# A change to a kernel

A Trainium2 kernel in Tile. Each change is traced through the code before it is run; then its result is given, and at the end why.

## The inputs

From the reference program:

~~~python
kernel_name = 'mk_adaln_d2_jaxref_r8_508d01'
~~~

The reference program's inputs, by name, type and shape:

~~~text
L0_attn_x: float32 [32, 256, 128]
L0_attn_Wq: float32 [128, 128]
L0_attn_bq: float32 [128]
L0_attn_Wk: float32 [128, 128]
L0_attn_bk: float32 [128]
L0_attn_Wv: float32 [128, 128]
L0_attn_bv: float32 [128]
L0_attn_Wo: float32 [128, 128]
L0_attn_bo: float32 [128]
L0_attn_slopes: float32 [16]
L0_ffn_router_weight: float32 [128, 16]
L0_ffn_gate_up_proj: float32 [16, 128, 128]
L0_ffn_gate_up_proj_bias: float32 [16, 128]
L0_ffn_down_proj: float32 [16, 64, 128]
L0_ffn_down_proj_bias: float32 [16, 128]
L0_c: float32 [32, 128]
L0_wmod: float32 [128, 768]
L1_attn_W_query: float32 [16, 128, 8]
L1_attn_W_key: float32 [16, 128, 8]
L1_attn_W_val: float32 [16, 128, 8]
L1_attn_W_out: float32 [16, 8, 128]
L1_ffn_router_w: float32 [16, 128]
L1_ffn_Wg: float32 [16, 128, 64]
L1_ffn_Wu: float32 [16, 128, 64]
L1_ffn_Wd: float32 [16, 64, 128]
L1_ffn_Sg: float32 [128, 256]
L1_ffn_Su: float32 [128, 256]
L1_ffn_Sd: float32 [256, 128]
L1_ffn_shared_gate_w: float32 [128, 1]
L1_c: float32 [32, 128]
L1_wmod: float32 [128, 768]
~~~

## The kernel

This version passes the check below. Parts that the changes do not touch are left out, as marked.

~~~python
import math
from contextlib import ExitStack
import concourse.bass as bass
import concourse.tile as tile
from concourse import mybir
from concourse.masks import make_identity
from concourse._compat import with_exitstack
F32 = mybir.dt.float32
U32 = mybir.dt.uint32
I32 = mybir.dt.int32
AF = mybir.ActivationFunctionType
ALU = mybir.AluOpType
AX = mybir.AxisListType
PSUM = bass.MemoryType.PSUM
B, S, D = 32, 256, 128
H, HD = 16, 8
E, FI, FS = 16, 64, 256
EPS = 1e-5
P = 128
CB = 2
CT = CB * S
NT = CT // P
NCHUNK = B // CB
NQ = S // P
G, J, R = 2, 8, 16
ST, A, W = 4, 2, 32
R_ROW, R_COL = HD, HD + 1
# ... lines 28 to 34 stand in the diff
        self.first, self.end = GROUPS[k]
        self.l = self.first // NCHUNK
        self.tokens = (self.end - self.first) * CT
        self.stride = self.tokens + P
        self.rows = E * self.stride + P
        self.tiles = 2 * self.tokens // P + E
        self.batches = self.tiles // NT
        self.gathered = self.l == 0
HR = D + 2
H_W, H_ID = D, D + 1
NOWHERE = 4 * B * S
TILES = 2 * 8 * CT // P + E
V_BQ, V_BK, V_SQ, V_SK, V_KONE, V_QONE, V_BO, V_BG, V_BU, V_SG = 0, 2, 4, 6, 8, 9, 10, 11, 19, 27
NVEC = 28
@with_exitstack
def two_layers(
# ... lines 51 to 76 left out
    wd1: bass.AP,
# ... lines 78 to 81 left out
):
    nc = tc.nc
    scale = 1.0 / math.sqrt(HD)
    const = ctx.enter_context(tc.tile_pool(name="const", bufs=1))
    def loaded(name, src, shape, eng=None):
        t = const.tile(shape, F32, tag=name, name=name)
        (eng or nc.sync).dma_start(t, src)
        return t
    xs = []
    def load_x(c):
        t = const.tile([P, NT, D], F32, tag=f"x{c}", name=f"x{c}")
        nc.sync.dma_start(t, x[c * CB : (c + 1) * CB].rearrange("b (t p) f -> p (b t) f", p=P))
        xs.append(t)
    load_x(0)
    vec = loaded("vec", vecs, [P, NVEC], nc.scalar)
    wq = [loaded("wq0", wq0, [P, G * P])]
    wk = [loaded("wk0", wk0, [P, G * P])]
# ... lines 99 to 102 left out
    groups = [Group(k) for k in range(len(GROUPS))]
    for c in range(1, NCHUNK):
        load_x(c)
    wq.append(loaded("wq1", wq1, [P, G * P]))
    wk.append(loaded("wk1", wk1, [P, G * P]))
    wv.append(loaded("wv1", wv1, [P, D]))
    wo.append(loaded("wo1", wo1, [P, D]))
    wr1g = const.tile([P, E + 1], F32, tag="wr1g", name="wr1g")
    nc.sync.dma_start(wr1g[:, :E], wr1)
    wr.append(wr1g)
    sg = loaded("sg1", sg1, [P, FS])
    su = loaded("su1", su1, [P, FS])
    sd = loaded("sd1", sd1, [P, 2, D])
    dram = ctx.enter_context(tc.tile_pool(name="dram", bufs=1, space=bass.MemoryType.DRAM))
    hs = [dram.tile([g.rows, HR], F32, tag=f"hs{g.k}", name=f"hs{g.k}") for g in groups]
    ys = [
# ... lines 119 to 121 left out
        for g in groups
    ]
    rows = [dram.tile([B, 7 * D], F32, tag=f"rows{l}", name=f"rows{l}") for l in range(2)]
    bgt = dram.tile([E, 2, FI], F32, tag="bgt", name="bgt")
    ident = const.tile([P, P], F32, tag="ident", name="ident")
    make_identity(nc, ident)
# ... lines 128 to 130 left out
    pos = passing.enter_context(tc.tile_pool(name="pass", bufs=1)).tile([P, S], F32, tag="pos", name="pos")
    nc.gpsimd.iota(pos, [[1, S]], base=0, channel_multiplier=0, allow_small_or_imprecise_dtypes=True)
    iota_e = const.tile([P, NT, E], F32, tag="iota_e", name="iota_e")
    nc.gpsimd.iota(iota_e, [[0, NT], [1, E]], base=0, channel_multiplier=0, allow_small_or_imprecise_dtypes=True)
    vaug = []
    for i in range(2):
        t = const.tile([P, NT, G * ST, A, W], F32, tag=f"vaug{i}", name=f"vaug{i}")
        nc.gpsimd.memset(t, 0.0)
        for a in range(A):
            nc.gpsimd.memset(t[:, :, :, a, a * R + HD : a * R + HD + 1], 1.0)
        vaug.append(t)
    mpad = []
    for i in range(2):
        t = const.tile([P, G, NQ, J, R], F32, tag=f"mpad{i}", name=f"mpad{i}")
        nc.gpsimd.memset(t, 0.0)
        mpad.append(t)
    bqs = const.tile([P, G], F32, tag="bqs", name="bqs")
    nc.vector.tensor_scalar(
        bqs, vec[:, V_BQ : V_BQ + G], scale, vec[:, V_QONE : V_QONE + 1], ALU.mult, ALU.add
    )
    masks = const.tile([P, A], F32, tag="masks", name="masks")
# ... lines 152 to 155 left out
    nc.vector.tensor_scalar(kones, masks, vec[:, V_KONE : V_KONE + 1], None, ALU.mult)
    chosen = const.tile([P, NCHUNK, NT, 2], F32, tag="chosen", name="chosen")
    rowed = const.tile([P, NCHUNK, 2, NT], F32, tag="rowed", name="rowed")
    kadd = const.tile([P, G, S], F32, tag="kadd", name="kadd")
    for g in range(G):
        nc.vector.tensor_scalar(
            kadd[:, g, :], pos, vec[:, V_SK + g : V_SK + g + 1], vec[:, V_BK + g : V_BK + g + 1], ALU.mult, ALU.add
# ... lines 163 to 165 left out
    part = const.tile([P, 1], F32, tag="part", name="part")
    nc.gpsimd.iota(part, [[0, 1]], base=0, channel_multiplier=1, allow_small_or_imprecise_dtypes=True)
    below = const.tile([P, P], F32, tag="below", name="below")
    nc.vector.tensor_scalar(below, pos[:, :P], part, None, ALU.is_gt)
    ebase = {}
    for s_ in sorted({g.stride for g in groups}):
        ebase[s_] = const.tile([P, NT, E], F32, tag=f"ebase{s_}", name=f"ebase{s_}")
        nc.vector.tensor_scalar(ebase[s_], iota_e, float(s_), None, ALU.mult)
    ids = const.tile([P, TILES // 2, 2], U32, tag="ids", name="ids")
    nc.gpsimd.iota(ids, [[2 * P, TILES // 2], [1, 2]], base=0, channel_multiplier=2)
    empty = const.tile([P, HR], F32, tag="empty", name="empty")
    nc.gpsimd.memset(empty, 0.0)
    nc.gpsimd.iota(empty.bitcast(U32)[:, H_ID:], [[0, 1]], base=NOWHERE, channel_multiplier=0)
    for g in groups:
        nc.sync.dma_start(hs[g.k][E * g.stride :, :], empty)
    tile0 = const.tile([E, TILES], F32, tag="tile0", name="tile0")
    nc.gpsimd.iota(tile0, [[P, TILES]], base=0, channel_multiplier=0, allow_small_or_imprecise_dtypes=True)
    upto = const.tile([E, E], F32, tag="upto", name="upto")
    nc.vector.tensor_scalar(upto, pos[:E, :E], part[:E], None, ALU.is_ge)
    nc.vector.tensor_copy(wr1g[:, E : E + 1], vec[:, V_SG : V_SG + 1])
    aT = const.tile([FI + 1, NT, P], F32, tag="aT", name="aT")
    nc.gpsimd.memset(aT[FI : FI + 1], 2.0)
    passing.close()
    mods, acts, wms = [], [], []
    with tc.tile_pool(name="mod", bufs=2) as mp, tc.tile_pool(name="modp", bufs=2, space=PSUM) as mpp:
        def finished(m, l, shape):
            for k in (1, 4):
                nc.vector.tensor_scalar(m[:, k, :], m[:, k, :], 1.0, None, ALU.add)
            for k in (2, 5):
                sgn = mp.tile(list(shape), F32, tag="sgn", name=f"sgn{l}_{k}")
                nc.vector.tensor_scalar(sgn, m[:, k, :], 0.0, 2.0, ALU.is_ge, ALU.mult)
                neg = mp.tile(list(shape), F32, tag="neg", name=f"neg{l}_{k}")
                nc.vector.tensor_scalar(neg, m[:, k, :], -1.0, 0.25, ALU.mult, ALU.max)
                mag = mp.tile(list(shape), F32, tag="mag", name=f"mag{l}_{k}")
                nc.vector.tensor_tensor(mag, m[:, k, :], neg, ALU.max)
                nc.vector.scalar_tensor_tensor(m[:, k, :], sgn, -1.0, mag, ALU.add, ALU.mult)
        for l in range(2):
# ... lines 203 to 207 left out
            nc.scalar.activation(sig, ct, AF.Tanh, scale=0.5)
            act = mp.tile([P, B], F32, tag="silu", name=f"silu{l}")
            nc.vector.tensor_scalar(sig, sig, 0.5, 0.5, ALU.mult, ALU.add)
            nc.vector.tensor_tensor(act, ct, sig, ALU.mult)
            acts.append(act)
            wms.append(wm)
# ... lines 214 to 221 left out
            mods.append(m)
        wide_ = mp.tile([P, 2, B], F32, tag="wide", name="wide")
        nc.vector.tensor_copy(wide_[:, 0, :], bvc.to_broadcast([P, B]))
        nc.vector.tensor_copy(wide_[:, 1, :], vec[:, V_BO : V_BO + 1].to_broadcast([P, B]))
        bop = mpp.tile([B, D], F32, tag="bop", name="bop")
        nc.tensor.matmul(bop, wide_[:, 0, :], wo[0], start=True, stop=False)
        nc.tensor.matmul(bop, wide_[:, 1, :], ident, start=False, stop=True)
        for l in range(2):
            ps = [mpp.tile([B, 3, D], F32, tag="rps", name=f"rps{l}_{n}") for n in range(2)]
# ... lines 231 to 238 left out
            if l == 0:
                nc.vector.tensor_tensor(r[:, 6, :], r[:, 2, :], bop, ALU.mult)
# ... lines 241 to 244 left out
        nc.tensor.transpose(bt, vec[:, V_BG : V_BG + 2 * NPAIR], ident)
        bts = mp.tile([2 * NPAIR, P], F32, tag="bts", name="bts")
        nc.scalar.copy(bts, bt)
        for n in range(2):
            for a_ in range(2):
                nc.scalar.dma_start(
                    bgt.rearrange("(q a) n i -> a n q i", a=2)[a_, n],
                    bts[n * NPAIR : (n + 1) * NPAIR, a_ * FI : (a_ + 1) * FI],
                )
    scattered = [[] for _ in groups]
    returned = [[] for _ in groups]
    def apart(ins, group, kept):
        tc.declare_no_dep(ins.ins, group=group, reason="rows of their own")
        tc.add_to_no_dep_group(group, ins.ins)
        kept.append(ins.ins)
    def behind(ins, kept):
        for k in kept:
            tc.add_manual_dep(
                ins.ins,
                k.name,
                mybir.DependencyInfo(mybir.DependencyClass.Sync, mybir.DependencyReason.DATA),
                reason="reads rows of any of them",
            )
    def per_seq(t, i):
        return t[:, i * S : (i + 1) * S]
    def of_seq(t):
        return t.rearrange("p (i n) d -> p i n d", i=CB)
    def wide_row(r):
        return r.unsqueeze(2).to_broadcast([P, CB, NT // CB, D])
# ... lines 274 to 280 stand in the diff
    small = ctx.enter_context(tc.tile_pool(name="small", bufs=2))
    expp = ctx.enter_context(tc.tile_pool(name="expp", bufs=4))
    psc = ctx.enter_context(tc.tile_pool(name="psc", bufs=1, space=PSUM))
    ppv = ctx.enter_context(tc.tile_pool(name="ppv", bufs=1, space=PSUM))
    mm = ctx.enter_context(tc.tile_pool(name="pmm", bufs=1, space=PSUM))
    pe_ = ctx.enter_context(tc.tile_pool(name="pex", bufs=1, space=PSUM))
    ctx.enter_context(
        tc.manual_schedule(engines={et.PE, et.Activation, et.DVE, et.Pool, et.SP})
    )
    qas, kas, krs, q2s, exs, pvs, cus, ctxs = {}, {}, {}, {}, {}, {}, {}, {}
    xns, hTs, cxs, ps, routes, sts, zts = {}, {}, {}, {}, {}, {}, {}
    gbs, bcs, wogs, hrows, places, slots, yts, cnts = {}, {}, {}, {}, {}, {}, {}, {}
    def unit(t):
        b, w = divmod(t, 4)
        C, w2 = divmod(b, CB * G)
        return C, w2 // G, w2 % G, w // 2, w % 2
    NU = CHUNKS * CB * G * 4
    AHEAD = 10
    def single(name):
        return mm.tile([P, CT], F32, tag="mm", name=name)
    def stats(C, ab, n):
        l, c = where(C)
        u = f"_{ab}{C}"
        if n == 0:
            st = small.tile([P, NT, 6], F32, tag=f"st{ab}", name=f"st{u}")
            mv = small.tile([P, NT, 2], F32, tag=f"mv{ab}", name=f"mv{u}")
            sts[C, ab] = st, mv
        st, mv = sts[C, ab]
        for t in range(2 * n, 2 * n + 2):
            nc.vector.bn_stats(st[:, t, :], xs[c][:, t, :])
            nc.vector.bn_aggr(mv[:, t, :], st[:, t, :])
        if n == 1:
            ve = small.tile([P, NT], F32, tag=f"ve{ab}", name=f"ve{u}")
            nc.vector.tensor_scalar(ve, mv[:, :, 1], EPS, None, ALU.add)
            sts[C, ab] = ve, mv
    def power(C, ab):
        ve, mv = sts[C, ab]
        rstd = small.tile([P, NT], F32, tag=f"rstd{ab}", name=f"rstd_{ab}{C}")
        nc.gpsimd.tensor_tensor(rstd, ve, mhalf, ALU.pow)
        sts[C, ab] = rstd, mv
    def offset(C, ab):
        rstd, mv = sts[C, ab]
        off = small.tile([P, NT], F32, tag=f"off{ab}", name=f"off_{ab}{C}")
        nc.vector.scalar_tensor_tensor(off, mv[:, :, 0], -1.0, rstd, ALU.mult, ALU.mult)
        sts[C, ab] = off, rstd
    def norm(C, ab, n):
        l, c = where(C)
        u = f"_{ab}{C}"
        if n == 0:
            xns[C, ab] = once.tile([P, NT, D], F32, tag=f"xn{ab}", name=f"xn{u}")
        off, rstd = sts[C, ab]
        for t in range(2 * n, 2 * n + 2):
            nc.scalar.activation(
                xns[C, ab][:, t, :],
                xs[c][:, t, :],
                AF.Identity,
                bias=off[:, t : t + 1],
                scale=rstd[:, t : t + 1],
            )
    def turned(xn, u):
        p = single(f"xnT{u}")
        for t in range(NT):
            nc.tensor.transpose(p[:, t * P : (t + 1) * P], xn(t), ident)
# ... lines 344 to 346 left out
    def mod_a(C):
        l, c = where(C)
        hTs[C] = once.tile([P, CT], F32, tag="hT", name=f"hT_a{C}")
        for i in range(CB):
            b = c * CB + i
            nc.scalar.activation(
                per_seq(hTs[C], i),
# ... lines 354 to 356 left out
                scale=mods[l][:, 1, b : b + 1],
            )
    def fetch_rows(C):
        l, c = where(C)
        bcs[C] = work.tile([P, CB, 3, D], F32, tag="bc", name=f"bc_{C}")
        nc.sync.dma_start(
            bcs[C].rearrange("p i k d -> p i (k d)"),
            rows[l][c * CB : (c + 1) * CB, 2 * D : 5 * D].partition_broadcast(P),
        )
        if l == 0:
            gbs[C] = once.tile([P, CB, D], F32, tag="gb", name=f"gb_{C}")
            nc.sync.dma_start(
                gbs[C], rows[l][c * CB : (c + 1) * CB, 6 * D :].partition_broadcast(P)
            )
    def add_bias(C):
        l, c = where(C)
        if l == 0:
            nc.vector.tensor_tensor(
                of_seq(xs[c]), of_seq(xs[c]), wide_row(gbs[C]), ALU.add
            )
    def gate_wo(C):
        l, c = where(C)
        wogs[C] = once.tile([P, CB, D], F32, tag="wog", name=f"wog_{C}")
        nc.gpsimd.tensor_tensor(
            wogs[C], wo[l].unsqueeze(1).to_broadcast([P, CB, D]), bcs[C][:, :, 0, :], ALU.mult
        )
    def h_rows(C):
        xn = xns[C, "b"]
        nc.gpsimd.tensor_tensor(of_seq(xn), of_seq(xn), wide_row(bcs[C][:, :, 2, :]), ALU.mult)
        hrows[C] = work.tile([P, NT, 2, HR], F32, tag="hrow", name=f"hrow_{C}")
        nc.gpsimd.tensor_tensor(
            hrows[C][:, :, 0, :D].rearrange("p (i n) d -> p i n d", i=CB),
            of_seq(xn),
            wide_row(bcs[C][:, :, 1, :]),
# ... lines 391 to 396 stand in the diff
    def turn_b(C):
        ps["tb", C] = turned(lambda t: hrows[C][:, t, 0, :D], f"_b{C}")
    def keep_h(C):
        hTs[C, "b"] = work.tile([P, CT], F32, tag="hTb", name=f"hT_b{C}")
        nc.scalar.copy(hTs[C, "b"], ps["tb", C])
    def logits(C):
        l, c = where(C)
        lp = mm.tile([P, NT, E + l], F32, tag="mm", name=f"lp_{C}")
        for t in range(NT):
            nc.tensor.matmul(
                lp[:, t, :], hTs[C, "b"][:, t * P : (t + 1) * P], wr[l], start=True, stop=True
# ... lines 408 to 414 stand in the diff
        val = small.tile([P, NT, E], F32, tag="val", name=f"val{u}")
        m8 = small.tile([P, NT, 8], F32, tag="m8", name=f"m8{u}")
        i8 = small.tile([P, NT, 8], U32, tag="i8", name=f"i8{u}")
        ix = chosen[:, c] if l == 0 else small.tile([P, NT, 2], F32, tag="ix", name=f"ix{u}")
        def two(t):
            nc.vector.max(m8[:, t, :], val[:, t, :])
            nc.vector.max_index(i8[:, t, :], m8[:, t, :], val[:, t, :])
        if l == 0:
            nc.vector.tensor_copy(val, lp)
            yield
            two(0)
            yield
            two(1)
            two(2)
            yield
            two(3)
            d = small.tile([P, NT, 2], F32, tag="d", name=f"d{u}")
            nc.vector.tensor_tensor(
                d, m8[:, :, 0:2], m8[:, :, 0:1].to_broadcast([P, NT, 2]), ALU.subtract
            )
            top = small.tile([P, NT, 2], F32, tag="top", name=f"top{u}")
            nc.scalar.activation(top, d, AF.Exp)
        else:
            lg = small.tile([P, NT, E + 1], F32, tag="lg", name=f"lg{u}")
            nc.vector.tensor_copy(lg, lp)
            yield
            mx = small.tile([P, NT, 1], F32, tag="mx", name=f"mx{u}")
            nc.vector.tensor_reduce(mx[:, :, 0], lg[:, :, :E], AX.X, ALU.max)
            df = small.tile([P, NT, E], F32, tag="df", name=f"df{u}")
            nc.vector.tensor_tensor(df, lg[:, :, :E], mx.to_broadcast([P, NT, E]), ALU.subtract)
            ex = small.tile([P, NT, E], F32, tag="exr", name=f"exr{u}")
            nc.scalar.activation(ex, df, AF.Exp)
            zt = small.tile([P, NT, 1], F32, tag="zt", name=f"zt{u}")
            nc.scalar.activation(zt, lg[:, :, E : E + 1], AF.Tanh, scale=0.5)
            yield
            zts[C] = small.tile([P, NT, 1], F32, tag="z", bufs=4, name=f"z{u}")
            nc.vector.tensor_scalar(zts[C], zt, 1.0, 0.25, ALU.add, ALU.mult)
            sm = small.tile([P, NT, 1], F32, tag="sm", name=f"sm{u}")
            nc.vector.tensor_reduce(sm[:, :, 0], ex, AX.X, ALU.add)
            nc.vector.reciprocal(sm, sm)
            nc.vector.tensor_tensor(val, ex, sm.to_broadcast([P, NT, E]), ALU.mult)
            two(0)
            yield
# ... lines 458 to 460 left out
            top = m8
        nc.vector.tensor_copy(ix, i8[:, :, 0:2])
        yield
        rs = small.tile([P, NT, 1], F32, tag="rs", name=f"rs{u}")
        nc.vector.tensor_tensor(rs, top[:, :, 0:1], top[:, :, 1:2], ALU.add)
        nc.vector.reciprocal(rs, rs)
        nc.vector.scalar_tensor_tensor(
            hrows[C][:, :, :, H_W], top[:, :, 0:2], 0.5, rs.to_broadcast([P, NT, 2]), ALU.mult, ALU.mult
        )
        oh = small.tile([P, 2, NT, E], F32, tag="oh", name=f"oh{u}")
        for n in range(2):
            nc.vector.tensor_tensor(
                oh[:, n], iota_e, ix[:, :, n : n + 1].to_broadcast([P, NT, E]), ALU.is_equal
# ... lines 474 to 479 stand in the diff
            nc.gpsimd.memset(cnt[:, 0, :], 0.0)
        else:
            nc.gpsimd.tensor_copy(cnt[:, 0, :], cnts[C - 1][:, NT, :])
        for t in range(NT):
            nc.gpsimd.tensor_tensor(cnt[:, t + 1, :], cnt[:, t, :], both[:, t, :], ALU.add)
        cnts[C] = cnt
# ... lines 486 to 502 stand in the diff
        nc.vector.tensor_reduce(sf, oh, AX.X, ALU.add)
# ... lines 504 to 509 stand in the diff
            out=hs[g.k],
            out_offset=bass.IndirectOffsetOnAxis(ap=slots[C][:, k, t : t + 1], axis=0),
            in_=hrows[C][:, t, k, :],
            in_offset=None,
            bounds_check=g.rows - 1,
# ... lines 515 to 523 stand in the diff
        return gr
    shifts, gslots = {}, {}
    def y_slots(X):
        C = X - NCHUNK
        if C < 0:
            return
        oh = small.tile([P, 2, NT, E], F32, tag="oh2", bufs=1, name=f"oh2_{C}")
        for n in range(2):
            nc.vector.tensor_tensor(
                oh[:, n],
                iota_e,
                chosen[:, C, :, n : n + 1].to_broadcast([P, NT, E]),
                ALU.is_equal,
            )
        nc.vector.tensor_tensor(
            oh,
            oh,
            shifts[group_of(C).k].unsqueeze(1).unsqueeze(1).to_broadcast([P, 2, NT, E]),
            ALU.mult,
        )
        sh = small.tile([P, 2, NT], F32, tag="sh", name=f"sh_{C}")
        nc.vector.tensor_reduce(sh, oh, AX.X, ALU.add)
        gslots[C] = small.tile([P, 2, NT], U32, tag="gslot", name=f"gslot_{C}")
        nc.vector.tensor_tensor(gslots[C], sh, rowed[:, C], ALU.add)
    def y_gather(X, k):
        C = X - NCHUNK
# ... lines 550 to 552 left out
        if k == 0:
            yts[C] = work.tile([P, NT, D], F32, tag="y", name=f"yt{C}"), gate_rows(C)
        for t in range(NT):
            ins = nc.gpsimd.indirect_dma_start(
                out=yts[C][0][:, t, :],
                out_offset=None,
                in_=ys[g.k],
                in_offset=bass.IndirectOffsetOnAxis(ap=gslots[C][:, k, t : t + 1], axis=0),
                compute_op=ALU.add if k else ALU.bypass,
            )
            if k == 0 and t == 0:
                behind(ins, returned[g.k])
            yield
# ... lines 566 to 572 stand in the diff
                ys[g.k][r0 : r0 + 2 * CT, :].rearrange("(t p k) d -> k p t d", p=P, k=2)[k],
# ... lines 574 to 583 stand in the diff
        nc.vector.tensor_tensor(of_seq(y), of_seq(y), wide_row(gr), ALU.mult)
        nc.vector.tensor_tensor(xs[c], y, xs[c], ALU.add)
    gathers = {}
    def y_load(X, n):
        if X < NCHUNK:
            return
        if n == 0:
            gathers[X] = [y_gather(X, k) for k in range(2)]
        for _ in range(2):
            next(gathers[X][n // 2])
    def y_add(X):
        if X >= NCHUNK:
            y_added(X - NCHUNK)
    def proj_q(C, g):
        l, c = where(C)
        ps["q", C, g] = single(f"qp_{C}_{g}")
        nc.tensor.matmul(
            ps["q", C, g], wq[l][:, g * P : (g + 1) * P], hTs[C], start=True, stop=True
        )
    def keep_q(C, g):
        l, c = where(C)
        if g == 0:
            qas[C] = work.tile([P, G, CT], F32, tag="qa", name=f"qa_{C}")
        to, of = qas[C][:, g, :], ps["q", C, g]
        if l == 0:
            nc.scalar.activation(to, of, AF.Identity, bias=bqs[:, g : g + 1], scale=scale)
        else:
            nc.scalar.mul(to, of, scale)
    def proj_k(C, g):
        l, c = where(C)
        ps["k", C, g] = single(f"kp_{C}_{g}")
        nc.tensor.matmul(
            ps["k", C, g], wk[l][:, g * P : (g + 1) * P], hTs[C], start=True, stop=True
        )
    def mask_k(C, g, of):
        for a in range(A):
            nc.scalar.activation(
# ... lines 621 to 624 left out
                scale=masks[:, a : a + 1],
            )
    def keep_k(C, g):
        l, c = where(C)
        if g == 0:
            kas[C] = work.tile([P, A, G, CT], F32, tag="ka", name=f"ka_{C}")
        of = ps["k", C, g]
# ... lines 632 to 634 left out
        krs[C, g] = once.tile([P, CT], F32, tag="kr", name=f"kr_{C}_{g}")
        nc.vector.tensor_tensor(
            krs[C, g].rearrange("p (i s) -> p i s", i=CB),
            of.rearrange("p (i s) -> p i s", i=CB),
            kadd[:, g : g + 1, :].to_broadcast([P, CB, S]),
            ALU.add,
        )
    def keep_k2(C, g):
        if where(C)[0] == 0:
            mask_k(C, g, krs[C, g])
    def proj_v(C):
        l, c = where(C)
        vp = mm.tile([P, NT, D], F32, tag="mm", name=f"vp_{C}")
        for t in range(NT):
            nc.tensor.matmul(
                vp[:, t, :], hTs[C][:, t * P : (t + 1) * P], wv[l], start=True, stop=True
            )
        ps["v", C] = vp
    def keep_v(C):
        for a in range(A):
            nc.scalar.copy(
                vaug[C % 2][:, :, :, a, a * R : a * R + HD],
                ps["v", C].rearrange("p t (g a d) -> p t g a d", a=A, d=HD)[:, :, :, a, :],
            )
    def copy_pv(C, i):
        cus[C, i] = once.tile([P, G, S], F32, tag="cu", name=f"cu_{C}_{i}")
        nc.scalar.copy(cus[C, i], pvs[C, i])
    def turn_pv(C, i):
        tp = mm.tile([P, NQ * G * J, R], F32, tag="mm", name=f"tp_{C}_{i}")
        for n in range(NQ):
            for g in range(G):
                m = (n * G + g) * J
                nc.tensor.transpose(
                    tp[:, m : m + J, :].rearrange("p j r -> p (j r)"),
                    cus[C, i][:, g, n * P : (n + 1) * P],
                    ident,
                )
        ps["tp", C, i] = tp
    def divide(C, i):
        tp = ps["tp", C, i]
        rec = small.tile([P, NQ * G * J, 1], F32, tag="rec", name=f"rec_{C}_{i}")
        nc.vector.reciprocal(rec, tp[:, :, HD : HD + 1])
        cx = once.tile([P, NQ * G * J, HD], F32, tag="cx", name=f"cx_{C}_{i}")
        nc.vector.tensor_tensor(cx, tp[:, :, 0:HD], rec.to_broadcast([P, NQ * G * J, HD]), ALU.mult)
        cxs[C, i] = cx
    def turn_ctx(C, i):
        ps["c", C, i] = single(f"cT_{C}_{i}")
        for n in range(NQ):
            nc.tensor.transpose(
                ps["c", C, i][:, n * P : (n + 1) * P],
                cxs[C, i][:, n * G * J : (n + 1) * G * J].rearrange("p g d -> p (g d)"),
                ident,
            )
    def keep_ctx(C, i):
        if i == 0:
            ctxs[C] = once.tile([P, CT], F32, tag="ctxT", name=f"ctxT_{C}")
        nc.scalar.copy(per_seq(ctxs[C], i), ps["c", C, i][:, :S])
    def proj_o(C):
        ps["y", C] = mm.tile([P, NT, D], F32, tag="mm", name=f"y_{C}")
        for t in range(NT):
            nc.tensor.matmul(
                ps["y", C][:, t, :],
                ctxs[C][:, t * P : (t + 1) * P],
                wogs[C][:, t * CB // NT, :],
# ... lines 699 to 714 left out
    def shift_q(C, i):
        q2 = work.tile([P, G, S], F32, tag="q2", name=f"q2_{C}_{i}")
# ... lines 717 to 777 left out
        C = t // 16 + dc
        if 0 <= C < CHUNKS:
            what(C, *rest)
    def pair(kind, name):
        return psc.tile([P, 2, NQ * S], F32, tag=f"sc{kind}", name=name)
    def maxima_parts(t):
        C, i, s, a, half = unit(t)
# ... lines 785 to 797 left out
        def after():
            to = mpad[i][:, s, :, 4 * half + a : 4 * half + a + 3 : 2, R_ROW]
# ... lines 800 to 808 left out
        C, i, s, a, half = unit(t)
# ... lines 810 to 828 left out
    def values(t, n):
        C, i, s, a, _ = unit(t)
        if s == 0 and a == 0 and n == 0:
            pvs[C, i] = ppv.tile([P, G, S], F32, tag="pv", name=f"pv_{C}_{i}")
# ... lines 833 to 841 left out
    def bank(n, name):
        return pe_.tile([P, CT], F32, tag=f"e{n}", name=name)
# ... lines 844 to 851 left out
    weights = {}
# ... lines 853 to 868 left out
        weights[l] = wgu.rearrange("p e n -> p (e n)"), wdd.rearrange("p e d -> p (e d)")
    tables = {}
    def table_jobs(g):
# ... lines 872 to 876 left out
        end = once.tile([E, 1], F32, tag="end", name=f"end{k}")
# ... lines 878 to 914 left out
        def looked_up(p):
# ... lines 916 to 923 left out
            if g.gathered:
                shifts[k] = small.tile([P, E], F32, tag="shift", name=f"shift{k}")
# ... lines 926 to 928 left out
        return [
            (f"count{k}", count, counted),
            (f"add{k}", add_up, added_up),
            (f"look{k}", look_up, looked_up),
        ]
    hl, es, bgs, xTs, gus, acs, yps, yws, pst, mids = {}, {}, {}, {}, {}, {}, {}, {}, {}, {}
    def load(g, b):
        k = g.k
        hl[k, b] = work.tile([P, NT, HR], F32, tag="hl", bufs=5, name=f"hl{k}_{b}")
        for q, v in enumerate(held(tables[k][:, 1, b * NT : (b + 1) * NT], et.SP, g.rows - P)):
            ins = nc.sync.dma_start(hl[k, b][:, q, :], hs[k][bass.ds(v, P), :])
            if b == 0 and q == 0:
                behind(ins, scattered[k])
    def load_bias(g, b):
        k = g.k
        if g.l == 0:
            bgs[k, b] = once.tile([1, NT, 2 * FI], F32, tag="bg", name=f"bg{k}_{b}")
            flat = bgt.rearrange("e n i -> (e n i)").rearrange("(o f) -> o f", o=1)
            for q, v in enumerate(held(tables[k][:, 0, b * NT : (b + 1) * NT], et.SP, (E - 1) * P)):
                nc.sync.dma_start(bgs[k, b][:, q, :], flat[:, bass.ds(v, P)])
    def turn(g, b):
        k = g.k
        es[k, b] = held(tables[k][:, 0, b * NT : (b + 1) * NT], et.PE, (E - 1) * P)
        p = bank("a", f"t{k}_{b}").rearrange("p (q n) -> p q n", q=NT)
        for q in range(NT):
            nc.tensor.transpose(p[:, q, :], hl[k, b][:, q, :D], ident)
        pst[k, b] = p
    def keep_turned(g, b):
        k = g.k
        xTs[k, b] = once.tile([P, NT, P], F32, tag="xT", name=f"xT{k}_{b}")
        nc.scalar.copy(xTs[k, b], pst[k, b])
    def up(g, b):
        k = g.k
        p = bank("a", f"gu{k}_{b}")
# ... lines 963 to 967 left out
        for q in range(NT):
            nc.tensor.matmul(
                gus[k, b][:, q, :],
                xTs[k, b][:, q, :],
                weights[g.l][0][:, bass.ds(es[k, b][q], P)],
# ... lines 973 to 975 left out
    def act_1(g, b):
        k = g.k
        gate, upv = gus[k, b][:, :, :FI], gus[k, b][:, :, FI:]
        s = once.tile([P, NT, FI], F32, tag="s", name=f"s{k}_{b}")
        a_ = once.tile([P, NT, FI], F32, tag="a", name=f"a{k}_{b}")
        acs[k, b] = a_
        if g.l == 0:
            g1 = once.tile([P, NT, FI], F32, tag="g1", name=f"g1{k}_{b}")
            nc.vector.tensor_scalar(g1, gate, LIMIT, None, ALU.min)
            nc.vector.tensor_scalar(a_, upv, LIMIT, -LIMIT, ALU.min, ALU.max)
            mids[k, b] = s, g1
        else:
            nc.scalar.activation(s, gate, AF.Tanh, scale=0.5)
            nc.vector.scalar_tensor_tensor(a_, s, 1.0, gate, ALU.add, ALU.mult)
            nc.vector.tensor_tensor(a_, upv, a_, ALU.mult)
    def act_1b(g, b):
        if g.l == 0:
            s, g1 = mids[g.k, b]
            nc.scalar.activation(s, g1, AF.Tanh, scale=ALPHA / 2)
    def act_2(g, b):
        if g.l == 0:
            k = g.k
            s, g1 = mids[k, b]
            nc.vector.scalar_tensor_tensor(g1, s, 1.0, g1, ALU.add, ALU.mult)
            nc.vector.scalar_tensor_tensor(acs[k, b], acs[k, b], 1.0, g1, ALU.add, ALU.mult)
    def turn_act(g, b):
        k = g.k
        p = bank("b", f"aT{k}_{b}").rearrange("p (q n) -> p q n", q=NT)
        for q in range(NT):
            nc.tensor.transpose(p[:FI, q, :], acs[k, b][:, q, :], ident)
        pst["a", k, b] = p
    def keep_act(g, b):
        nc.scalar.copy(aT[:FI], pst["a", g.k, b][:FI])
    def down(g, b):
        k = g.k
        kk = FI + 1 - g.l
        yps[k, b] = bank("b", f"y{k}_{b}").rearrange("p (q n) -> p q n", q=NT)
        for q in range(NT):
            nc.tensor.matmul(
                yps[k, b][:, q, :],
                aT[:kk, q, :],
                weights[g.l][1][:kk, bass.ds(es[k, b][q], P)],
# ... lines 1018 to 1020 left out
    def weigh(g, b):
        k = g.k
        yws[k, b] = work.tile([P, NT, D], F32, tag="yw", bufs=3, name=f"yw{k}_{b}")
        nc.vector.tensor_tensor(
            yws[k, b], yps[k, b], hl[k, b][:, :, H_W : H_W + 1].to_broadcast([P, NT, D]), ALU.mult
        )
    def give(g, b, q):
        k = g.k
        ins = nc.gpsimd.indirect_dma_start(
            out=ys[k],
            out_offset=bass.IndirectOffsetOnAxis(
                ap=hl[k, b].bitcast(U32)[:, q, H_ID : H_ID + 1], axis=0
            ),
            in_=yws[k, b][:, q, :],
            in_offset=None,
            bounds_check=2 * g.tokens - 1,
            oob_is_err=False,
        )
        apart(ins, f"give{k}", returned[k])
    def put(g, b):
        k = g.k
        ins = nc.sync.dma_start(
# ... lines 1043 to 1048 stand in the diff
        hT = hTs[C, "b"]
        def gate_job(n):
            def pe(p):
                nc.tensor.matmul(p, sg[:, n * P : (n + 1) * P], hT, start=True, stop=True)
            def others(p):
                sas[C, n] = a_ = work.tile([P, CT], F32, tag="sa", name=f"sa{C}_{n}")
                nc.scalar.activation(a_, p, AF.Tanh, scale=0.5)
                nc.vector.scalar_tensor_tensor(a_, a_, 1.0, p, ALU.add, ALU.mult)
            return (f"sg{C}_{n}", pe, others)
        def up_job(n):
            def pe(p):
                nc.tensor.matmul(p, su[:, n * P : (n + 1) * P], hT, start=True, stop=True)
            def others(p):
                nc.vector.tensor_tensor(sas[C, n], p, sas[C, n], ALU.mult)
                if n == 1:
                    sgr[C] = once.tile([P, CB, D], F32, tag="gb", name=f"sgr{C}")
                    nc.sync.dma_start(
                        sgr[C],
                        rows[l][c * CB : (c + 1) * CB, 5 * D : 6 * D].partition_broadcast(P),
                    )
            return (f"su{C}_{n}", pe, others)
        def down_pe(p):
            so = p.rearrange("p (t d) -> p t d", t=NT)
            for t in range(NT):
                for n in range(2):
                    nc.tensor.matmul(
                        so[:, t, :],
                        sas[C, n][:, t * P : (t + 1) * P],
                        sd[:, n, :],
# ... lines 1078 to 1080 left out
        def down_others(p):
            so = p.rearrange("p (t d) -> p t d", t=NT)
            o = work.tile([P, NT, D], F32, tag="sa", name=f"so_{C}")
            for t in range(NT):
                nc.vector.scalar_tensor_tensor(
                    o[:, t, :],
                    so[:, t, :],
                    zts[C][:, t, :],
                    sgr[C][:, t * CB // NT, :],
                    ALU.mult,
                    ALU.mult,
                )
            return lambda: nc.vector.tensor_tensor(xs[c], o, xs[c], ALU.add)
        return [gate_job(0), up_job(0), gate_job(1), up_job(1), (f"so{C}", down_pe, down_others)]
# ... lines 1095 to 1123 stand in the diff
            assert done[g.k] < 16 * (g.first + NCHUNK - 3) + 13, (g.k, done[g.k])
    last_of_0 = max(done[g.k] for g in groups if g.l == 0)
    plan(20, early, fetch_weights, 0)
    plan(last_of_0 + 1, early, fetch_weights, 1)
    def store(C):
        nc.sync.dma_start(
            out[(C - NCHUNK) * CB : (C - NCHUNK + 1) * CB].rearrange("b (t p) f -> p (b t) f", p=P),
            xs[C - NCHUNK],
        )
    END = 0
    out_from = 0
    for g in groups:
        if g.l == 0:
            continue
        out_from = max(out_from, done[g.k] + 1)
# ... lines 1139 to 1148 stand in the diff
        for n in range(2):
            stats(C, "a", n)
        power(C, "a")
        offset(C, "a")
        if C == 0:
            for n in range(2):
                norm(C, "a", n)
            turn_a(C)
            mod_a(C)
            for g_ in range(G):
                proj_k(C, g_)
                keep_k(C, g_)
                proj_q(C, g_)
# ... lines 1162 to 1165 left out
    for t in range(-AHEAD, END):
        place = t % 16
        m2, after2 = weigh_parts(t) if 0 <= t < NU else ([], None)
        m1, after1 = maxima_parts(t + AHEAD) if t + AHEAD < NU else ([], None)
# ... lines 1170 to 1172 left out
        if place in on_pe_mid:
            do(t, *on_pe_mid[place])
        then = [others(p) for others, p in after_job]
        after_job.clear()
        for f, args in early.get(t, ()):
            f(*args)
        for stage in on_others[place]:
# ... lines 1180 to 1186 left out
        for f in then:
            if f:
                f()
        for stage in on_others_late.get(place, ()):
            if t < 0 and stage[0] is offset and t // 16 + stage[1] == 1:
                continue
            do(t, *stage)
        for f, args in behind_.get(t, ()):
            f(*args)
        if 2 <= t <= NU + 1:
            values(t // 2 * 2 - 1, t % 2)
        if place in on_pe and not (t < 0 and on_pe[place][0] is proj_v):
            do(t, *on_pe[place])
# ... lines 1200 to 1214 stand in the diff
    f = {k: np.asarray(v) for k, v in d.items()}
    c = np.ascontiguousarray
    def heads(w):
        o = np.zeros((w.shape[0], G, J, R), np.float32)
        o[..., :HD] = w.reshape(w.shape[0], G, J, HD)
        return o.reshape(w.shape[0], G * P)
    def rows(v):
        return heads(v[None]).reshape(G, P).T
    def at(r, v):
        o = np.zeros((J, R, G), np.float32)
        o[:, r, :] = np.broadcast_to(v, (H,)).reshape(G, J).T
        return o.reshape(P, G)
    def down(w):
        return c(w.reshape(NPAIR, 2 * FI, D).transpose(1, 0, 2)).reshape(P, NPAIR * D)
# ... lines 1229 to 1231 left out
    vec[:, V_BQ : V_BQ + G] = rows(f["L0_attn_bq"])
    vec[:, V_BK : V_BK + G] = rows(f["L0_attn_bk"])
    vec[:, V_SQ : V_SQ + G] = at(R_ROW, f["L0_attn_slopes"])
    vec[:, V_SK : V_SK + G] = at(R_COL, f["L0_attn_slopes"])
    vec[:, V_KONE] = at(R_ROW, np.float32(1))[:, 0]
    vec[:, V_QONE] = at(R_COL, np.float32(1))[:, 0]
# ... lines 1238 to 1242 left out
    sel = np.zeros((NPAIR, 2, FI, E), np.float32)
# ... lines 1244 to 1246 left out
    gu = f["L0_ffn_gate_up_proj"]
    return {
# ... lines 1249 to 1261 left out
        "wg0": wide(gu[:, :, ::2]),
        "wu0": wide(gu[:, :, 1::2]),
        "wd0": down(f["L0_ffn_down_proj"]),
# ... lines 1265 to 1272 left out
        "wd1": down(f["L1_ffn_Wd"]),
# ... lines 1274 to 1277 left out
def kernel(**inputs):
# ... lines 1279 to 1289 left out
    args["out"] = nc.dram_tensor("out_0_dram", (B, S, D), F32, kind="ExternalOutput").ap()
# ... lines 1291 to 1294 left out
~~~

## The check

Each version is built for the chip and then run in the instruction-level simulator with its race detector on. The run must end, and the outputs must be finite and agree with the reference within bounds. A version can fail by a data race, a semaphore race, a deadlock, NaN or inf, wrong values, a read of memory that it has not written, or a refusal by the build. The simulator fills memory that was never written with NaN and refuses most reads of bytes that still belong to an earlier tile. Tile gives a tile its slot at its first write; tiles of one tag take their slots in the order in which the code first writes them, while other ready work may be reordered; a deadlock over slots is found when the kernel is built. The race detector takes semaphore waits and drains, with what follows from them, as order. Queue order serves between TensorE's matmuls and transposes, except in the row-tile case below; on another engine it does not order a compute instruction's write after an earlier compute instruction's read, whatever the distance. It also counts as data races, when nothing orders them, two engines on one PSUM bank and 32-partition quadrant, reads included; two matmuls from different row tiles of one tiling mode into one bank and quadrant; and two Pool instructions in which different Q7 cores both read or both write the same 16 partitions, the cores being counted from each operand's start partition. A wait on an engine's compute instruction covers its earlier compute instructions. Most reads of SBUF or PSUM bytes last written under another tensor's name are refused, padding included.

## Change 1, to the kernel above

~~~diff
--- before.py
+++ after.py
@@ -28,7 +28,8 @@
 NPAIR = E // 2
 ALPHA, LIMIT = 1.702, 7.0
 CHUNKS = 2 * NCHUNK
-GROUPS = ((0, 8), (8, 16), (16, 24), (24, 29), (29, 32))
+GROUPS = ((0, 8), (8, 16), (16, 24), (24, 29), (29, 31))
+LAST = CHUNKS - 1
 class Group:
     def __init__(self, k):
         self.k = k
@@ -274,7 +275,7 @@
     def where(C):
         return divmod(C, NCHUNK)
     def group_of(C):
-        return next(g for g in groups if g.first <= C < g.end)
+        return next((g for g in groups if g.first <= C < g.end), None)
     et = mybir.EngineType
     work = ctx.enter_context(tc.tile_pool(name="work", bufs=2))
     once = ctx.enter_context(tc.tile_pool(name="once", bufs=1))
@@ -391,6 +392,8 @@
             ALU.add,
         )
     def h_twice(C):
+        if C == LAST:
+            return
         at = (C - group_of(C).first) * NT
         nc.vector.tensor_copy(hrows[C].bitcast(U32)[:, :, :, H_ID], ids[:, at : at + NT, :])
         nc.scalar.copy(hrows[C][:, :, 1, :D], hrows[C][:, :, 0, :D])
@@ -408,7 +411,9 @@
             )
         routes[C] = router(lp, C)
     def route(C):
-        next(routes[C])
+        if C != LAST:
+            next(routes[C])
+    everyone = []
     def router(lp, C):
         l, c = where(C)
         u = f"_{C}"
@@ -474,6 +479,19 @@
             )
         yield
         both = small.tile([P, NT, E], F32, tag="both", name=f"both{u}")
+        if C == LAST:
+            every = small.tile([P, NT, E], F32, tag="at", name=f"every{u}")
+            for n, to in enumerate((every, both)):
+                nc.vector.tensor_tensor(
+                    to,
+                    oh[:, n],
+                    hrows[C][:, :, n, H_W : H_W + 1].to_broadcast([P, NT, E]),
+                    ALU.mult,
+                )
+            nc.vector.tensor_tensor(every, every, both, ALU.add)
+            everyone.append(every)
+            yield
+            return
         nc.gpsimd.tensor_tensor(both, oh[:, 0], oh[:, 1], ALU.add)
         cnt = small.tile([P, NT + 1, E], F32, tag="cnt", bufs=3, name=f"cnt{u}")
         if C == group_of(C).first:
@@ -486,17 +504,23 @@
         places[C] = oh, both
         yield
     def rank(C):
+        if C == LAST:
+            return
         rk = mm.tile([P, NT, E], F32, tag="mm", name=f"rk_{C}")
         oh, both = places[C]
         nc.tensor.matmul(rk, below, both, start=True, stop=False)
         nc.tensor.matmul(rk, ones, cnts[C][:, :NT, :], start=False, stop=True)
         ps["rk", C] = rk
     def slot_1(C):
+        if C == LAST:
+            return
         at = small.tile([P, NT, E], F32, tag="at", name=f"at_{C}")
         nc.vector.tensor_tensor(at, ps["rk", C], ebase[group_of(C).stride], ALU.add)
         oh, _ = places[C]
         nc.gpsimd.tensor_tensor(oh, oh, at.unsqueeze(1).to_broadcast([P, 2, NT, E]), ALU.mult)
     def slot_2(C):
+        if C == LAST:
+            return
         oh, _ = places[C]
         l, c = where(C)
         sf = rowed[:, c] if l == 0 else small.tile([P, 2, NT], F32, tag="sf", name=f"sf_{C}")
@@ -504,6 +528,8 @@
         slots[C] = small.tile([P, 2, NT], U32, tag="slot", name=f"slot_{C}")
         nc.vector.tensor_copy(slots[C], sf)
     def scatter(C, n):
+        if C == LAST:
+            return
         t, k = divmod(n, 2)
         g = group_of(C)
         ins = nc.gpsimd.indirect_dma_start(
@@ -515,9 +541,9 @@
             oob_is_err=False,
         )
         apart(ins, f"scatter{g.k}", scattered[g.k])
-    def gate_rows(C):
-        l, c = where(C)
-        gr = once.tile([P, CB, D], F32, tag="yg", name=f"yg{C}")
+    def gate_rows(C, tag="yg"):
+        l, c = where(C)
+        gr = once.tile([P, CB, D], F32, tag=tag, name=f"yg{C}")
         nc.sync.dma_start(
             gr, rows[l][c * CB : (c + 1) * CB, 5 * D : 6 * D].partition_broadcast(P)
         )
@@ -566,7 +592,12 @@
     def y_fetch(C):
         g = group_of(C)
         r0 = 2 * (C - g.first) * CT
-        y = [work.tile([P, NT, D], F32, tag="y", name=f"yt{C}_{k}") for k in range(2)]
+        if g is groups[-1]:
+            y = work.tile([P, A, G, CT], F32, tag="ka", name=f"yt{C}").rearrange(
+                "p a g (t d) -> (a g) p t d", d=D
+            )[:2]
+        else:
+            y = [work.tile([P, NT, D], F32, tag="y", name=f"yt{C}_{k}") for k in range(2)]
         for k in range(2):
             ins = nc.sync.dma_start(
                 y[k],
@@ -574,10 +605,11 @@
             )
             if k == 0:
                 behind(ins, returned[g.k])
-        yts[C] = y[0], gate_rows(C), y[1]
+        yts[C] = y[0], gate_rows(C, "wog" if C == LAST - 1 else "yg"), y[1]
     def y_summed(C):
         y, gr, y1 = yts[C]
-        nc.gpsimd.tensor_tensor(y, y, y1, ALU.add)
+        eng = nc.vector if C >= GROUPS[-2][0] else nc.gpsimd
+        eng.tensor_tensor(y, y, y1, ALU.add)
     def y_added(C):
         l, c = where(C)
         y, gr = yts[C][:2]
@@ -1043,6 +1075,78 @@
             ys[k][b * CT : (b + 1) * CT, :].rearrange("(q p) d -> p q d", p=P), yws[k, b]
         )
         returned[k].append(ins.ins)
+    sums, dn_ps, dn_as, dn_aT, dn_pt = [], {}, {}, {}, {}
+    UNITS = [(t, part) for t in range(NT) for part in (0, 1, 2)]
+    def pairs_weights():
+        t = work.tile([P, G, CT], F32, tag="qa", name="wpairs")
+        t = t.rearrange("p g (q d) -> p (g q) d", d=D)
+        nc.sync.dma_start(t, wd1.rearrange("p (q d) -> p q d", d=D))
+        sums.append(t)
+    def dense_gates():
+        sums.append(gate_rows(LAST, "gb"))
+        sums.append(ppv.tile([P, G, S], F32, tag="pv", name="ysum").rearrange("p g (t d) -> p (g t) d", d=D))
+    def dense_up(n):
+        t, part = UNITS[n]
+        dn_ps[n] = p = pair(n % 2, f"du{n}")
+        hT = hTs[LAST, "b"][:, t * P : (t + 1) * P]
+        if part < 2:
+            for q in range(2):
+                at = (2 * part + q) * CT
+                nc.tensor.matmul(
+                    p[:, q, :], hT, weights[1][0][:, at : at + CT], start=True, stop=True
+                )
+        else:
+            for q, w in enumerate((sg, su)):
+                nc.tensor.matmul(p[:, 0, q * FS : (q + 1) * FS], hT, w, start=True, stop=True)
+    def dense_act(n):
+        t, part = UNITS[n]
+        p = dn_ps[n]
+        s = once.tile([P, CT], F32, tag="kr", name=f"ds{n}")
+        a_ = work.tile([P, G, S], F32, tag="q2", name=f"da{n}").rearrange("p g s -> p (g s)")
+        dn_as[n] = a_
+        if part < 2:
+            gu = p.rearrange("p k (e n i) -> p (k e) n i", n=2, i=FI)
+            gate, upv = gu[:, :, 0, :], gu[:, :, 1, :]
+            s, a_ = (v.rearrange("p (e i) -> p e i", i=FI) for v in (s, a_))
+            w = everyone[0][:, t, 8 * part : 8 * part + 8].unsqueeze(2).to_broadcast([P, 8, FI])
+        else:
+            gate, upv = p[:, 0, :FS], p[:, 0, FS:]
+            s, a_ = s[:, :FS], a_[:, :FS]
+            w = zts[LAST][:, t, :].to_broadcast([P, FS])
+        nc.scalar.activation(s, gate, AF.Tanh, scale=0.5)
+        nc.vector.scalar_tensor_tensor(a_, s, 1.0, gate, ALU.add, ALU.mult)
+        nc.vector.tensor_tensor(a_, upv, a_, ALU.mult)
+        nc.vector.tensor_tensor(a_, a_, w, ALU.mult)
+    def dense_turn(n):
+        m = 4 if UNITS[n][1] < 2 else 2
+        dn_pt[n] = single(f"dt{n}")
+        for q in range(m):
+            nc.tensor.transpose(
+                dn_pt[n][:, q * P : (q + 1) * P], dn_as[n][:, q * P : (q + 1) * P], ident
+            )
+    def dense_keep(n):
+        m = 4 if UNITS[n][1] < 2 else 2
+        dn_aT[n] = once.tile([P, CT], F32, tag=("ctxT", "hT")[n % 2], name=f"dT{n}")
+        nc.scalar.copy(dn_aT[n][:, : m * P], dn_pt[n][:, : m * P])
+    def dense_down(n):
+        t, part = UNITS[n]
+        w = sums[0][:, 4 * part : 4 * part + 4, :] if part < 2 else sd
+        m = 4 if part < 2 else 2
+        for q in range(m):
+            nc.tensor.matmul(
+                sums[2][:, t, :],
+                dn_aT[n][:, q * P : (q + 1) * P],
+                w[:, q, :],
+                start=(part == 0 and q == 0),
+                stop=(part == 2 and q == m - 1),
+            )
+    def dense_add(t):
+        l, c = where(LAST)
+        y = work.tile([P, NT, D], F32, tag="yw", bufs=3, name=f"dy{t}")[:, 0, :]
+        nc.vector.tensor_tensor(y, sums[2][:, t, :], sums[1][:, t * CB // NT, :], ALU.mult)
+        nc.vector.tensor_tensor(xs[c][:, t, :], y, xs[c][:, t, :], ALU.add)
+        i, n = divmod(t, NT // CB)
+        nc.sync.dma_start(out[c * CB + i, n * P : (n + 1) * P, :], xs[c][:, t, :])
     sas, sgr = {}, {}
     def shared_jobs(C):
         l, c = where(C)
@@ -1095,29 +1199,37 @@
     early, behind_, late = {}, {}, {}
     def plan(at, where_, f, *args):
         where_.setdefault(at, []).append((f, args))
-    done = {}
+    done, starts = {}, {}
     free_from = 0
     for g in groups:
-        base = max(16 * (g.end + 1) + 11, free_from)
-        base += (1 - base) % 3
+        base = max(16 * (g.end + 1) + (11 if g.k < 3 else 12), free_from)
+        if g.k < 3:
+            base += (1 - base) % 3
+        starts[g.k] = base
         for b in range(g.batches):
-            s0 = base + 3 * (b + b // 3 if g.k == 2 else b)
-            plan(s0 - (5 if b else 2), early, load, g, b)
+            if g.k < 3:
+                s0 = base + 3 * (b + b // 3 if g.k == 2 else b)
+                plan(s0 - (5 if b else 2), early, load, g, b)
+                back, end_ = 4, 6
+            else:
+                s0 = base + 2 * b
+                plan(s0 - (3 if b else 2), early, load, g, b)
+                back, end_ = 3, 5
             plan(s0 - 1, early, load_bias, g, b)
             plan(s0, late, turn, g, b)
             plan(s0 + 1, early, keep_turned, g, b)
             plan(s0 + 1, late, up, g, b)
             plan(s0 + 2, early, act_1, g, b)
             plan(s0 + 2, behind_, act_1b, g, b)
-            plan(s0 + 4, early, act_2, g, b)
-            plan(s0 + 4, late, turn_act, g, b)
-            plan(s0 + 5, early, keep_act, g, b)
-            plan(s0 + 5, late, down, g, b)
-            plan(s0 + 6, early, weigh, g, b)
+            plan(s0 + back, early, act_2, g, b)
+            plan(s0 + back, late, turn_act, g, b)
+            plan(s0 + back + 1, early, keep_act, g, b)
+            plan(s0 + back + 1, late, down, g, b)
+            plan(s0 + end_, early, weigh, g, b)
             if g.gathered:
-                plan(s0 + 6, behind_, put, g, b)
+                plan(s0 + end_, behind_, put, g, b)
             for q in range(0 if g.gathered else NT):
-                plan(s0 + (6, 7, 7, 8)[q], behind_, give, g, b, q)
+                plan(s0 + end_ + ((0, 1, 1, 2) if g.k < 3 else (0, 0, 1, 1))[q], behind_, give, g, b, q)
         free_from = s0 + 3
         done[g.k] = s0 + (6 if g.gathered else 8)
         if g.l == 0:
@@ -1139,10 +1251,28 @@
         for C in range(g.first, g.end):
             plan(out_from, behind_, y_fetch, C)
             plan(out_from + 2, behind_, y_summed, C)
-            plan(out_from + 3, behind_, y_added, C)
-            plan(out_from + 4, behind_, store, C)
+            plan(out_from + 2 if C >= GROUPS[-2][0] else out_from + 3, behind_, y_added, C)
+            plan(out_from + 3 if C >= GROUPS[-2][0] else out_from + 4, behind_, store, C)
             END = max(END, out_from + 5)
-            out_from += 2 if C >= GROUPS[-2][0] else 4
+            out_from += 1 if g is groups[-1] else 3 if C >= GROUPS[-2][0] else 4
+    plan(16 * LAST + 2, early, pairs_weights)
+    D0 = 16 * (LAST + 1) + 13
+    plan(D0 - 1, behind_, dense_gates)
+    for n in range(len(UNITS) + 2):
+        if n >= 2:
+            plan(D0 + n, late, dense_down, n - 2)
+            if UNITS[n - 2][1] == 2:
+                plan(D0 + n + 1, early, dense_add, UNITS[n - 2][0])
+        if n < len(UNITS):
+            plan(D0 + n, late, dense_up, n)
+            plan(D0 + n + 1, early, dense_act, n)
+        if 1 <= n <= len(UNITS):
+            plan(D0 + n, late, dense_turn, n - 1)
+            plan(D0 + n + 1, early, dense_keep, n - 1)
+    END = max(END, D0 + len(UNITS) + 4)
+    for at, n in ((D0, 1), (D0 + 1, 4)):
+        early.setdefault(at, [])[:0] = [(lambda: [next(routes[LAST]) for _ in range(n_)], ()) for n_ in (n,)]
+    plan(D0, behind_, lambda: next(routes[LAST]))
     jobs = []
     after_job = []
     for C in range(2):
@@ -1200,15 +1330,18 @@
         for g in groups:
             if t == 16 * (g.end + 1) + 1:
                 jobs[:0] = table_jobs(g)
-        if place == 12 and NCHUNK <= t // 16 - 1 < CHUNKS:
+        if place == 12 and NCHUNK <= t // 16 - 1 < LAST:
             jobs.extend(shared_jobs(t // 16 - 1))
         for f, args in late.get(t, ()):
             f(*args)
-        if t % 3 == 0 and jobs:
-            name, pe, others = jobs.pop(0)
-            p = bank("a", name)
-            pe(p)
-            after_job.append((others, p))
+        if jobs and (t >= NU or (t < starts[3] and t % 3 == 0)):
+            for n in range(2 if t >= NU else 1):
+                if n == 1 and not (jobs and name[:2] == "sg" and jobs[0][0][:2] == "su"):
+                    break
+                name, pe, others = jobs.pop(0)
+                p = pair((t + n) % 2, name)[:, 0, :] if t >= NU else bank("a", name)
+                pe(p)
+                after_job.append((others, p))
     assert not jobs and not after_job
 def _laid_out(d):
     import numpy as np
~~~

### Trace

1. The diff, hunk by hunk.
- GROUPS: the last group becomes (29, 31), and LAST = 31. `group_of` may return None.
- `h_twice`, `rank`, `slot_1`, `slot_2`, `scatter` and `route` return early for chunk 31. The router gains a tail that fills `every` (tag "at").
- `gate_rows` takes a tag. `y_fetch` uses tag "ka" for the last group and "wog" for chunk 30. `y_summed` may run on VectorE.
- Dense path: tags "qa", "gb", "pv", sc0/sc1, "kr", "q2", "mm", "ctxT"/"hT", "yw".
- Plan: groups 3 and 4 step by 2 instead of 3, and `starts` is new. Output timing and END move.
- Job loop: shared jobs only below LAST. Jobs run when `t >= NU or (t < starts[3] and t % 3 == 0)`, on `pair` tiles after NU.

2. Constants. CT = 512, NT = 4, NCHUNK = 16, CHUNKS = 32, NU = 32*2*2*4 = 512. Group 2 has 4096 tokens, 80 tiles and 20 batches. Its base is max(411, ...), and (1 - 411) % 3 = 1 makes it 412. The last s0 is 412 + 3*(19 + 6) = 487, so free_from = 490. Group 3: max(16*30 + 12, 490) = 492, so starts[3] = 492. It has 2560 tokens, 56 tiles and 14 batches, with last s0 518 and free_from 521. Group 4: base max(524, 521) = 524, 8 batches, last s0 538.

3. Does chunk 31's router get the right number of steps? The six calls are one in `early` at D0 = 525, one in `behind_` at 525 and four at the front of `early` at 526. The printed layer-0 path has yields after the lp copy, `two(0)`, `two(2)`, the ix copy and `oh`, with the new tail as the sixth. The layer-1 path prints the same number, apart from left-out lines 458 to 460. The lambda's `n_` is bound per comprehension, so the late-binding suspicion closes. `everyone[0]` is appended before `dense_act(0)` at 526, since the router call was put in front of it.

4. Who writes the H_W column that `every` reads? The router writes `hrows[C][:, :, :, H_W]` for both n. `h_twice` only wrote the copy and H_ID, which chunk 31 no longer reads. The factor 0.5 is in H_W, and `zts` carries 0.25 * (tanh + 1). Both match (tanh + 1) * gate, so the dense scale agrees.

5. Accumulation in `sums[2]`: for each t the start is at part 0, q 0 and the stop at part 2. The t groups are opened one after another in one bank. The Trainium skill's PSUM page says first_mm clears written bits, not data, over the bank and quadrants. Group t is finished before group t+1 starts, so the finished columns keep their data. This closes.

6. Is group 3's load too early? It moves to 490. Table jobs enter at 481 and run at 483, 486 and 489. `others` of the last one runs at 490, before `early`. Group 1 in the passing code loads at 281, place 9, and group 3 now loads at place 10, so its scatters precede it as well. Whether `looked_up` fills everything at once stands partly in lines left out, so nothing rests on it.

7. The paused jobs. Which shared jobs are left when the pause begins? `jobs.extend(shared_jobs(28))` runs at t = 16*29 + 12 = 476 and adds five jobs: sg0, su0, sg1, su1, so. Even with no backlog from chunk 27 (added at 460, taken at 462, 465, 468, 471 and 474), the later trips are:
- 477: sg28_0.
- 480: su28_0.
- 481: `jobs[:0] = table_jobs(g)` puts three jobs in front.
- 483, 486, 489: the table jobs.
- 492: `t < starts[3]` is 492 < 492, false, and t >= 512 is false.
So sg28_1, su28_1 and so28 remain. No trip from 492 to 511 satisfies the condition. At 512 sg28_1 is popped, with su28_1 as the second job of that trip.

8. What do those jobs hold? `hT = hTs[C, "b"]` is bound to hT_b28, and sg28_1 does `nc.tensor.matmul(p, sg[:, ...], hT, ...)`. The tile comes from `work.tile([P, CT], F32, tag="hTb", ...)`, and `work` has bufs=2 with no override here. The tiles of this tag are written in the order 28, 29, 30: slots A, B, A.

9. When is hT_b30 first written? At t = 508, `shared_jobs(30)` reads `hTs[30, "b"]`, so `keep_h(30)` must stand in the code at or before 508. Similarly hT_b29 exists by 492. Therefore `nc.scalar.copy(hTs[30, "b"], ps["tb", 30])` is issued at least four trips before the TensorE reads of hT_b28 at 512. Its slot A is free only after all accessors of hT_b28, sg28_1 and su28_1 included.

10. Could the scheduler move sg28_1 forward? The code enters `tc.manual_schedule(engines={PE, Activation, DVE, Pool, SP})`, so these engines keep the code's order. `logits(30)` reads hT_b30 on TensorE. It must precede the router steps that produce `cnts[30]`, which group 4's count job needs at 513, and several yields lie between, so logits(30) comes before 512. The ring is: TensorE logits(30) needs ScalarE keep_h(30), keep_h(30) needs slot A released, and the release needs TensorE sg28_1, which stands behind logits(30) in the same queue.

11. Does the same ring exist in the passing code? There the condition was t % 3 == 0 with no pause. The remaining jobs of chunk 28 ran at 492, 495 and 498, and sg28_1 and su28_1 had read hT_b28 before the keep_h for chunk 30. The pause alone makes three hTb tiles live over two slots.

12. Remaining places, briefly. At t >= NU jobs and dense units share `pair` tags with bufs=1; whether kinds 0 and 1 are the existing tags stands in lines left out. The "ka" view has [P, 4, 2, 512], and (a g) gives 8 blocks of NT x D, of which two are used, each written by its own fetch, so it is filled before the sum. `sums[0]` in tag "qa" is [P, 2, 512], viewed as 8 blocks of 128, matching wd1's NPAIR * D = 1024.

13. Weighing. The slot ring on tag hTb follows from printed numbers alone: five job trips in 477..491, eight jobs wanting them, bufs=2, and hT_b30 written by 508. It is met on every schedule and at build, ahead of any value or race question. The forecast is a deadlock over tile slots.

Verdict before the run: it deadlocks (chance of passing: 6 in 100).

### Result

The version deadlocked.

~~~text
DeadlockException: Deadlock detected!
Tile hT_b30_21993 (needed by I-21994, InstTensorCopy from kernel.py::404) is waiting for a slot of tag 'hTb' of pool 'work' (bufs=2); all of that tag's slots are held by hT_b28_20238, hT_b29_21066.
Tile hl3_11_22166 (needed by I-22176, InstDMACopy from kernel.py::971) is waiting for a slot of tag 'hl' of pool 'work' (bufs=5); all of that tag's slots are held by hl3_10_22049, hl3_6_21604, hl3_7_21714, hl3_8_21831, hl3_9_21935.
If the tiles on a line above must be live at the same time, raise bufs= for their tag or give some of them another tag.
  line 1424, in kernel: with _tile.TileContext(nc) as tc:
~~~

## Trying a fix

Steps 7 to 10 found it: the message's hT_b30 waits for tag hTb (bufs=2), held by hT_b28 and hT_b29, whose paused jobs stand later on TensorE; hl3_11 waits behind them. Chunk 30 needs another slot, and tag hT falls idle then.

~~~diff
--- before.py
+++ after.py
@@ -401,5 +401,6 @@
         ps["tb", C] = turned(lambda t: hrows[C][:, t, 0, :D], f"_b{C}")
     def keep_h(C):
-        hTs[C, "b"] = work.tile([P, CT], F32, tag="hTb", name=f"hT_b{C}")
+        pool, tag = (once, "hT") if C == LAST - 1 else (work, "hTb")
+        hTs[C, "b"] = pool.tile([P, CT], F32, tag=tag, name=f"hT_b{C}")
         nc.scalar.copy(hTs[C, "b"], ps["tb", C])
     def logits(C):
~~~

hT_b28 and hT_b29 keep both hTb slots; hT_b31 takes hT_b28's after the jobs at 512. In tag hT, hT_b30 stands between hT_a31, whose projections likely end by 498, and dT1 at 528; su30_1 should read it near 521. No SBUF is added. The risks are a left-out late reader of hT_a31 and a hidden fault in the untested dense tail or the denser plan of groups 3 and 4. Chance of passing: 66 in 100.

The patched version passed the check.

The patched version passed, which bears out the ring on `hTb`; it was not run on a chip. The patch cures the fault and keeps the pause. In the one slot of tag `hT`, `hT_b30` now waits for `hT_a31`'s readers and `dT1` for `hT_b30`'s. "tag hT falls idle then" guessed at left-out lines. "after the jobs at 512" is false: `hT_b28` is last read at 516. The patch leaves tag `hl` as it was, so the wait of `hl3_11` went with the ring; the run does not show through which instruction it hung on it.

## Why change 1 failed

The rule is the check's slot rule: a tile's first write needs a free slot, and a slot is freed only by all accessors of its earlier tile. Under `manual_schedule` the listed engines keep code order, so a release that stands behind its own waiter never comes. Before the change `t % 3 == 0` took jobs without a pause, and chunk 28's readers of its tile preceded chunk 30's copy.

On a chip. The build stops while the instructions are being ordered, so no program exists and nothing reaches a chip.

The trace in hindsight. The forecast was right; steps 7 to 10 decided it. Step 7, "480: su28_0" and "At 512 sg28_1 is popped": the tables put in at 401 delay later jobs, so chunk 27's last runs at 477 and `sg28_0` at 480. Four jobs of chunk 28 remain; 512 takes `su28_0` alone, the tables take 513 to 515, and `sg28_1` with `su28_1` runs at 516. Step 11, "ran at 492, 495 and 498": four ran, at 492, 495, 498 and 501. Step 13, "eight jobs wanting them": nine. Step 12, "[P, 4, 2, 512]" and "8 blocks": `A` is 2, so the view has [P, 2, 2, 512] and four blocks, of which two are used. Step 3's reservation about lines 458 to 460 was fair: the printed yields number six, matching the six calls. The exact trip of `keep_h(30)` is left out; the result settles that the ring closes, and the patched version that another slot opens it.

To carry over. When a change pauses a job queue under a fixed schedule, carry the backlog forward and count how many tiles of each tag the waiting jobs still hold, against `bufs` and the next first write of that tag.
